# A change to a kernel

A Trainium2 kernel in raw Bass. Each change is traced through the code before it is run; then its result is given, and at the end why.

## The inputs

From the reference program:

~~~python
kernel_name = 'mk_adaln_ffn_d1_seqx_r8_5de5d0'
~~~

The reference program's inputs, by name, type and shape:

~~~text
x: float32 [32, 32, 256]
cond_2048: float32 [32, 256]
L0_cond_ada_w: float32 [256, 1536]
L0_cond_ada_b: float32 [1536]
L0_cond_qkv_w: float32 [256, 6144]
L0_cond_qkv_b: float32 [6144]
L0_cond_out_w: float32 [2048, 256]
L0_cond_out_b: float32 [256]
L0_cond_ffn_w1: float32 [256, 1024]
L0_cond_ffn_b1: float32 [1024]
L0_cond_ffn_w2: float32 [1024, 256]
L0_cond_ffn_b2: float32 [256]
L0_ffn_w1: float32 [1024, 256]
L0_ffn_g1: float32 [256]
L0_ffn_w2: float32 [1024, 256]
L0_ffn_g2: float32 [256]
L0_ffn_w3: float32 [256, 1024]
L0_ffn_g3: float32 [1024]
~~~

## The kernel

This version passes the check below. Parts that the changes do not touch are left out, as marked.

~~~python
from contextlib import ExitStack
import concourse.bass as bass
from concourse import mybir
F32 = mybir.dt.float32
F32R = mybir.dt.float32r
BF16 = mybir.dt.bfloat16
ALU = mybir.AluOpType
ACT = mybir.ActivationFunctionType
AX = mybir.AxisListType
P = 128
LN_EPS = 1e-6
RMS_EPS = 1e-8
# ... lines 13 to 15 left out
TERN_ORDER = (2, 0, 1)
FFN_STEPS = 34
class Count:
    def __init__(self, sem, start=0):
        self.sem, self.start, self.n = sem, start, 0
    def up(self, instruction):
        instruction.then_inc(self.sem, 1)
        self.n += 1
        return self.start + self.n
def adaln_bitffn(nc, x, cond, ada_w, ada_b, qkv_w, qkv_b, out_w, out_b, ffn_w1, ffn_b1, ffn_w2, ffn_b2,
                 w1, g1, w2, g2, w3, g3, out):
    NB, TB, D = x.shape
    T = NB * TB
    NT = T // P
    KD = D // P
# ... lines 31 to 33 left out
    HG = 4
    NG = H // HG
    GC = HG * DH
    MLP = ffn_w1.shape[1]
    MT = MLP // P
    BPT = P // TB
    SM_SCALE = float(DH) ** -0.5
    QT = 2 * P
    NQ = T // QT
    QB = QT // TB
    NPROJ = HG + 2
    HALVES = 2
    HW = GC // HALVES
    MC = MLP // 2
# ... lines 48 to 57 left out
    gate_tiles_d = gate_rows_d.rearrange("(t j) c -> j t c", j=BPT)
    def row(ap1d, n=P):
        return ap1d.rearrange("(a c) -> a c", a=1).broadcast_to([n, ap1d.shape[0]])
    with ExitStack() as ctx:
# ... lines 62 to 65 left out
        ident = sb("ident", [P, P])
# ... lines 67 to 73 left out
        ada_t = sb("ada_t", [P, 4 * KD, NB])
        xin = sb("xin", [P, NT, D])
        x1 = sb("x1", [P, KD, T])
        x1_hi = sb("x1_hi", [P, KD, QT], F32R)
        x1_lo = sb("x1_lo", [P, KD, QT], F32R)
        CH = 2 * KD * HW
        VW = KD * GC
        SLOT = HALVES * CH
# ... lines 82 to 91 left out
        q_t = sb("q_t", [P, HG, QT])
        k_t = sb("k_t", [P, HG, QT])
        v_sb = sb("v_sb", [P, 2, GC])
        scores = sb("scores", [P, 2, HG, TB])
# ... lines 96 to 101 left out
        xa = sb("xa", [P, 2, D])
# ... lines 103 to 111 left out
        bn = sb("bn", [P, NT, 6])
        mv = sb("mv", [P, NT, 2])
        var_eps = sb("var_eps", [P, NT])
        rstd = sb("rstd", [P, NT])
# ... lines 116 to 120 left out
        x2_hi = sb("x2_hi", [P, KD, QT], F32R)
        x2_lo = sb("x2_lo", [P, KD, QT], F32R)
        h_hi = sb("h_hi", [P, MT, QT], F32R)
        h_lo = sb("h_lo", [P, MT, QT], F32R)
# ... lines 125 to 141 left out
        TW = MLP * KD
        work = sb("work", [P, 2 * TW + HG * D])
        bf_work = sb("bf_work", [P, 4 * D])
        hf = work[:, 0:MT * QT].rearrange("p (m t) -> p m t", m=MT)
# ... lines 146 to 148 left out
        xn2 = work[:, 2 * TW:2 * TW + 2 * D].rearrange("p (i d) -> p i d", i=2)
        x2 = work[:, 2 * TW:2 * TW + KD * QT].rearrange("p (k t) -> p k t", k=KD)
# ... lines 151 to 153 left out
        qt_bf = bf_work[:, 2 * D:4 * D].bitcast(BF16).rearrange("p (s j t) -> p s j t", s=2, j=2 * KD)
        hq_bf = bf_work[:, 0:2 * D].bitcast(BF16)
        hqt_bf = bf_work[:, 2 * D:4 * D].bitcast(BF16).rearrange("p (m t) -> p m t", m=MT)
        hsq_dump = work[:, TW + MLP:TW + MLP + 2 * D].bitcast(BF16)
        late_h = w_stage[:, 0:2 * MLP].rearrange("p (i c) -> p i c", i=2)
        late_xa = w_stage[:, 2 * MLP:2 * MLP + 2 * D].rearrange("p (i d) -> p i d", i=2)
        late_dump = w_stage[:, 2 * MLP + 2 * D:2 * MLP + 4 * D].bitcast(BF16)
        late_rows = wo_stage[:, :, :].rearrange("p h d -> p (h d)")
        late_hq = (late_rows[:, 0:2 * D].bitcast(BF16), x1[:, 1, 0:2 * D].bitcast(BF16))
        late_hqt = late_rows[:, 2 * D:4 * D].bitcast(BF16).rearrange("p (m t) -> p m t", m=MT)
        late_weighted = x1
        late_bias = x1[:, 0, 0:2 * D].rearrange("p (i d) -> p i d", i=2)
        assert KD == 2 and T == MLP
        w12_early = w12t[:, :, :, :].rearrange("p i k m -> p (i k m)").bitcast(F32)
        ada_w_sb = work[:, 0:KD * 6 * D].rearrange("p (k c) -> p k c", k=KD)
        tern_stage = [work[:, 0:TW], work[:, TW:2 * TW], w12_early]
        f1_stage = (work[:, 2 * TW:2 * TW + MLP], bf_work[:, 0:MLP])
        f2_stage = work[:, 0:TW]
        xn = bf_work[:, 0:4 * D].rearrange("p (s d) -> p s d", s=4)
        gate_rows = gate1[0:NB, :, :].rearrange("p a b -> p (a b)")
# ... lines 174 to 178 left out
        bank = [ctx.enter_context(nc.psum_tensor(f"bank{i}", [P, 512], F32)) for i in range(8)]
        proj_bank = bank[0:2]
        att_bank = bank[2:4]
        out_bank = bank[4]
        wide_bank = bank[5:7]
        turn_bank = bank[7]
        ffn2_bank = (turn_bank, wide_bank[0])
# ... lines 186 to 192 stand in the diff
        end_z_banks = (proj_bank, wide_bank)
        end_half_bank = (turn_bank, out_bank)
        ident_made = sem("ident_made")
        const_made = sem("const_made")
        ident_bf_made = sem("ident_bf_made")
        cond_in = sem("cond_in")
        bias_in = sem("bias_in")
# ... lines 200 to 269 left out
        var2_ready = sem("var2_ready")
        rstd2_ready = sem("rstd2_ready")
        xn2_ready = sem("xn2_ready")
        x2_turned = sem("x2_turned")
        x2_scaled = sem("x2_scaled")
        x2_ready = sem("x2_ready")
        x2_hi_made = sem("x2_hi_made")
# ... lines 277 to 316 left out
        def _(sp):
# ... lines 318 to 341 left out
            def load_gate(dst, i, Q, done):
                for j in range(BPT):
                    sp.dma_start(dst[j * TB:(j + 1) * TB, :, :],
                                 gate_tiles_d[j, bass.ds(2 * Q, 2), i * D:(i + 1) * D].unsqueeze(0).broadcast_to(
                                     [TB, 2, D])).then_inc(done, 16)
# ... lines 347 to 363 left out
            for dst, src in ((out_b_row[:, :], out_b), (b2_row[:, :], ffn_b2), (g12_row[:, 0, :], g1),
                             (g12_row[:, 1, :], g2)):
                sp.dma_start(dst, row(src)).then_inc(rows_in, 16)
# ... lines 367 to 388 left out
            def store(b, t):
                sp.wait_ge(out_ready, 2 * b + t + 1)
                sp.dma_start(out_d[:, bass.ds(2 * b + t, 1), :], xin[:, bass.ds(2 * b + t, 1), :]).then_inc(out_sent, 16)
# ... lines 392 to 425 left out
        def _(pe):
            def three_pass(dst, pairs, start=True, stop=True, late=None):
# ... lines 428 to 431 left out
                for i, (l, r) in enumerate(seq):
                    if late is not None and i == 2 * len(pairs):
                        pe.wait_ge(late[1], late[2])
                    mm = pe.matmul(dst, l, r, start=start and i == 0, stop=stop and i == len(seq) - 1)
                return mm
            def qk_unit(u, h, first=False, x1_late=None):
# ... lines 438 to 445 left out
                for s in range(2):
                    cols = [slice(c * CH + (s * KD + k) * HW + r * P, c * CH + (s * KD + k) * HW + (r + 1) * P)
                            for k in range(KD)]
                    mm = three_pass(proj_bank[h % 2][:, s * QT:(s + 1) * QT],
                                    [(w_hi[:, cols[k]], w_lo[:, cols[k]], x1_hi[:, k, :], x1_lo[:, k, :])
                                     for k in range(KD)], late=x1_late if s == 0 else None)
                mm.then_inc(projected, 1)
# ... lines 453 to 455 left out
            def v_unit(u, t):
# ... lines 457 to 460 left out
                tok = slice(t * P, (t + 1) * P)
                cols = [slice(SLOT + k * GC, SLOT + (k + 1) * GC) for k in range(KD)]
                three_pass(proj_bank[t][:, :],
                           [(x1_hi[:, k, tok], x1_lo[:, k, tok], w_hi[:, cols[k]], w_lo[:, cols[k]])
                            for k in range(KD)]).then_inc(projected, 1)
            def score(u, t, first=False):
# ... lines 467 to 469 left out
                tok = slice(t * P, (t + 1) * P)
                for h in range(HG):
                    mm = pe.matmul(att_bank[t][:, h * P:(h + 1) * P], q_t[:, h, tok], k_t[:, h, tok],
                                   start=True, stop=True)
                mm.then_inc(scored, 1)
            def attend(u, t):
                pe.wait_ge(v_kept, 2 * u + t + 1)
                pe.wait_ge(probs_turned, BPT * (2 * u + t + 1))
                for h in range(HG):
                    mm = pe.matmul(att_bank[t][:, h * P:(h + 1) * P], v_sb[:, t, h * P:(h + 1) * P],
                                   probs_t[:, t, h, :], start=True, stop=True)
                mm.then_inc(attended, 1)
# ... lines 482 to 492 left out
            for k in range(KD):
                mm = pe.transpose(proj_bank[0][:, k * NB:(k + 1) * NB], cond_rows[:, k * P:(k + 1) * P], ident[0:NB, 0:NB])
            mm.then_inc(turned0, 1)
            def ada_cols(dst, first, loaded):
                for j in range(2 * KD):
                    if j % KD == 0:
                        pe.wait_ge(loaded[j // KD], 16)
                    for k in range(KD):
                        c0 = first + j * P
                        mm = pe.matmul(dst[:, j * NB:(j + 1) * NB], ada_w_sb[:, k, c0:c0 + P], cond_t[:, k, :],
                                       start=(k == 0), stop=(k == KD - 1))
                mm.then_inc(ada_mm, 1)
            def x_turn(Q, slot, dst):
                pe.wait_ge(xn_ready, 2 * (Q + 1))
                for k in range(KD):
                    for j in range(2):
                        mm = pe.transpose(dst[:, k * QT + j * P:k * QT + (j + 1) * P],
                                          xn[:, 2 * slot + j, k * P:(k + 1) * P], ident[:, :])
                mm.then_inc(x_turned, 1)
# ... lines 512 to 514 left out
            pe.transpose(att_bank[0][:, 0:NBIAS], bias_rows, ident[0:NBIAS, 0:NBIAS]).then_inc(turned0, 1)
            side = wide_bank[1]
            def gates():
                pe.wait_ge(ada_made, 2)
                for j, c0 in enumerate((2 * D, 5 * D)):
                    for k in range(KD):
                        mm = pe.matmul(side[0:NB, j * D:(j + 1) * D], cond_t[:, k, :], ada_w_sb[:, k, c0:c0 + D],
                                       start=(k == 0), stop=(k == KD - 1))
                mm.then_inc(gate_mm, 1)
# ... lines 524 to 531 left out
            def tern_turn(p):
# ... lines 533 to 537 left out
                for b in range(2):
                    dst = (wide_bank[0], turn_bank)[b][:, :].bitcast(BF16)
                    for m in range(MT):
                        c0 = b * MLP + m * P if TERN_ORDER[p] == 2 else m * D + b * P
                        src = tern[p % 2][:, c0:c0 + P]
                        mm = pe.transpose(dst[:, m * P:(m + 1) * P], src, ident_bf[:, :])
                    mm.then_inc(tern_turned, 1)
            x_turn(0, 0, turn_bank)
            first_qk_unit(0, 0, first=True)
            for hg in range(NG):
                for h in range(1 if hg == 0 else 0, HG):
                    qk_unit(hg, h, first=(hg == 0))
                if hg == 0:
                    x_turn(1, 1, wide_bank[0])
# ... lines 552 to 573 left out
                    gates()
                elif hg == 1:
                    tern_total(1)
            def x2_turn(b, dst=turn_bank):
                pe.wait_ge(xn2_ready, 2 * b + 2)
                for k in range(KD):
                    for j in range(2):
# ... lines 581 to 589 stand in the diff
                        pe.wait_ge(gelu_done, MT * b + 2 * (pair - 1))
                    cols = slice(m * P, (m + 1) * P)
                    mm = three_pass(banks[pair % 2][:, (m % 2) * QT:(m % 2 + 1) * QT],
                                    [(f1_hi[:, k, cols], f1_lo[:, k, cols], x2_hi[:, k, :], x2_lo[:, k, :])
                                     for k in range(KD)],
                                    late=("rhs", x2_lo_made, b + 1) if m == 0 else None)
                    if m % 2 == 1:
                        mm.then_inc(ffn1_mm, 1)
            def ffn2(b, t):
                pe.wait_ge(h_hi_made, (MT // 2) * (b + 1))
                pe.wait_ge(f2_lo_made, 2)
                pe.wait_ge(x2_scaled, b + 1)
                tok = slice(t * P, (t + 1) * P)
                three_pass(ffn2_bank[t][:, 0:D],
                           [(h_hi[:, m, tok], h_lo[:, m, tok], f2_hi[:, m, :], f2_lo[:, m, :])
                            for m in range(MT)],
                           late=("lhsT", h_lo_made, (MT // 2) * (b + 1)) if t == 0 else None).then_inc(ffn2_mm, 1)
            def end_ffn2(b):
                last = MT // 2 - 1
                for j in range(MT // 2):
                    pe.wait_ge(h_hi_made, (MT // 2) * b + j + 1)
                    for t in range(2):
                        if j == 0 and t == 1:
                            pe.wait_ge(h_ready, 4 * b)
                        tok = slice(t * P, (t + 1) * P)
                        mm = three_pass(end_ffn2_bank[t][:, 0:D],
                                        [(h_hi[:, m, tok], h_lo[:, m, tok], f2_hi[:, m, :], f2_lo[:, m, :])
                                         for m in (2 * j, 2 * j + 1)], start=(j == 0), stop=(j == last),
                                        late=("lhsT", h_lo_made, (MT // 2) * b + j + 1) if t == 0 else None)
                        if j == last:
                            mm.then_inc(ffn2_mm, 1)
            def q_turn(b, t, bank=turn_bank):
# ... lines 622 to 625 left out
                dst = bank[:, t * D:(t + 1) * D].bitcast(BF16)
                for i in range(2):
                    for k in range(KD):
                        mm = pe.transpose(dst[:, (i * KD + k) * P:(i * KD + k + 1) * P],
                                          q_bf[:, t, i, k * P:(k + 1) * P], ident_bf[:, :])
                mm.then_inc(q_turned, 1)
            def z_product(b, t, c, banks=wide_bank, read=None):
# ... lines 633 to 636 left out
                for i in range(2):
                    for k in range(KD):
                        mm = pe.matmul(banks[i][:, :], qt_bf[:, t, i * KD + k, :], w12t[:, i, k, c * MC:(c + 1) * MC],
                                       start=(k == 0), stop=(k == KD - 1))
                mm.then_inc(z_mm, 1)
            def hq_turn(b, t, dst=turn_bank, rows=hq_bf, late=False, first=False):
# ... lines 643 to 652 left out
                for m in range(MT):
                    if first and m == MT // 2:
                        pe.wait_ge(hq_ready, 2 * b + t + 1)
                    mm = pe.transpose(dst[:, :].bitcast(BF16)[:, m * P:(m + 1) * P], rows[:, m * P:(m + 1) * P],
                                      ident_bf[:, :])
                mm.then_inc(hq_turned, 1)
            def last_product(b, t, dst, rows=hqt_bf, part=None):
                pe.wait_ge(hq_kept, 2 * b + t + 1)
                for m in range(MT) if part is None else range(part * MT // 2, (part + 1) * MT // 2):
                    mm = pe.matmul(dst[:, 0:D], rows[:, m, :], w3t[:, m, :], start=(m == 0), stop=(m == MT - 1))
                if part != 0:
                    mm.then_inc(last_mm, 1)
            with pe.Fori(0, NQ - 2) as g:
# ... lines 666 to 675 left out
                x_turn(g + 2, 0, wide_bank[0])
# ... lines 677 to 680 left out
                x2_turn(g)
# ... lines 682 to 687 left out
                ffn1(g)
# ... lines 689 to 720 left out
                last_product(g, 0, wide_bank[0])
# ... lines 722 to 726 left out
                last_product(g, 1, wide_bank[1])
            a, b = NQ - 2, NQ - 1
            for hg in range(NG):
# ... lines 730 to 732 left out
                for h in range(1 if hg == 0 else 0, HG):
                    qk_unit(u, h)
                    if hg == 1 and h == HG - 2:
                        x2_turn(a)
                if hg < NG - 1:
# ... lines 738 to 741 left out
                    if hg == 1:
                        ffn1(a)
# ... lines 744 to 761 left out
            pe.wait_ge(ffn2_read, 2 * b)
            for c in range(2):
                if c == 1:
                    pe.wait_ge(v_kept, 2 * (u + 1))
                z_product(a, 0, c, late_z_banks[c])
                attend(u, c)
            for t in range(2):
                out_proj(u, t, NG - 1)
# ... lines 770 to 777 stand in the diff
            last_product(a, 0, late_last_bank[0], late_hqt)
            q_turn(b, 0, end_q_bank)
            z_product(b, 0, 0, end_z_banks[0])
            pe.wait_ge(ffn2_read, 2 * b + 2)
            pe.wait_ge(hq_kept, 2 * a + 2)
            z_product(b, 0, 1, end_z_banks[1])
            q_turn(b, 1, end_q_bank)
            last_product(a, 1, late_last_bank[1], late_hqt)
# ... lines 786 to 791 left out
            for i in range(2):
# ... lines 793 to 796 left out
                for m in range(MT // 2):
                    c0 = (i * MT // 2 + m) * P
                    mm = pe.transpose(end_half_bank[i][:, 0:D].bitcast(BF16)[:, m * P:(m + 1) * P],
                                      late_hq[0][:, c0:c0 + P], ident_bf[:, :])
                mm.then_inc(hq_turned, 1)
            last_product(b, 0, late_last_bank[0], part=1)
            pe.wait_ge(out_ready, 2 * b)
            for m in range(MT):
# ... lines 805 to 808 left out
                mm = pe.matmul(late_last_bank[1][:, 0:D], late_hqt[:, m, :], w3t[:, m, :], start=(m == 0),
                               stop=(m == MT - 1))
            mm.then_inc(last_mm, 1)
        @block.vector
        def _(dve):
# ... lines 814 to 817 left out
            dve.tensor_copy(ident_bf[:, :], ident[:, :]).then_inc(ident_bf_made, 1)
            def x_stats(i):
                dve.wait_ge(x_in[i], 16)
                for t in (2 * i, 2 * i + 1):
                    n = own.up(dve.bn_stats(bn[:, t, :], xin[:, t, :]))
                for t in (2 * i, 2 * i + 1):
                    after(n)
                    n = own.up(dve.bn_aggr(mv[:, t, :], bn[:, t, :]))
                after(n)
                dve.tensor_scalar(var_eps[:, 2 * i:2 * i + 2], mv[:, 2 * i:2 * i + 2, 1], LN_EPS, None,
                                  ALU.add).then_inc(var_ready, 1)
            def x_norm(Q, slot, col):
                dve.wait_ge(rstd_ready, Q + 1)
                for t in range(2):
                    dve.tensor_scalar(xn[:, 2 * slot + t, :].unsqueeze(1), xin[:, bass.ds(2 * Q + t, 1), :],
                                      mv[:, col + t, 0:1], rstd[:, col + t:col + t + 1], ALU.subtract,
                                      ALU.mult).then_inc(xn_ready, 1)
            def x1_condition(Q, j):
                return ada_t[:, j:j + KD, bass.ds(Q * QB, QB)].unsqueeze(3).broadcast_to([P, KD, QB, TB])
            def x1_place(place):
                return x1[:, :, place * QT:(place + 1) * QT].rearrange("p k (b t) -> p k b t", b=QB)
            def x1_scale(Q, src, place):
                dve.wait_ge(x_turned, Q + 1)
                s4 = src[:, :].rearrange("p (k b t) -> p k b t", k=KD, b=QB)
                dve.tensor_tensor(x1_place(place), s4, x1_condition(Q, KD), ALU.mult).then_inc(x1_scaled, 1)
            def x1_shift(Q, place):
                dve.wait_ge(x1_scaled, Q + 1)
                dve.tensor_tensor(x1_place(place), x1_place(place), x1_condition(Q, 0), ALU.add).then_inc(x1_ready, 1)
            def x1_split(Q, place):
                src = x1[:, :, place * QT:(place + 1) * QT]
                dve.tensor_copy(x1_hi[:, :, :], src).then_inc(x1_hi_made, 1)
                dve.wait_ge(x1_hi_made, Q + 1)
                dve.tensor_tensor(x1_lo[:, :, :], src, x1_hi[:, :, :].bitcast(F32), ALU.subtract).then_inc(x1_lo_made, 1)
            def ada_columns(i, src):
                dve.wait_ge(ada_mm, i + 1)
                dst = ada_t[:, 2 * KD * i:2 * KD * (i + 1), :]
                first = 3 * KD * i
                n = own.up(dve.tensor_tensor(
                    dst, src[:, 0:2 * KD * NB].rearrange("p (j b) -> p j b", j=2 * KD),
                    bias_cols[:, first:first + 2 * KD].unsqueeze(2).broadcast_to([P, 2 * KD, NB]), ALU.add))
                after(n)
                dve.tensor_scalar(dst[:, KD:, :], dst[:, KD:, :], 1.0, None, ALU.add).then_inc(ada_made, 1)
            def split_qk(u, c, first=False):
                s = slice(c * CH, (c + 1) * CH)
# ... lines 862 to 874 left out
            def tern_thresholds(p):
# ... lines 876 to 878 left out
                dve.tensor_scalar(mean, wide_bank[1][:, i:i + 1], 1.0 / (MLP * D), None, ALU.mult).then_inc(abs_read, 1)
                dve.wait_ge(abs_read, p + 1)
                for j, sign in enumerate((ATANH_HALF, -ATANH_HALF)):
                    n = own.up(dve.tensor_scalar(thr[:, i, j:j + 1], mean, RMS_EPS, sign, ALU.add, ALU.mult))
                after(n)
            def tern_ratio():
                n = own.up(dve.tensor_scalar(ratio[:, :, 0], abs_mean[:, :], -1.0, 1.0, ALU.mult, ALU.add))
                after(n)
                n = own.up(dve.reciprocal(ratio[:, :, 1], ratio[:, :, 0]))
                after(n)
                n = own.up(dve.tensor_scalar(ratio[:, :, 0], abs_mean[:, :], 1.0, None, ALU.add))
                after(n)
                dve.tensor_tensor(ratio[:, :, 0], ratio[:, :, 0], ratio[:, :, 1], ALU.mult).then_inc(ratio_ready, 1)
            def tern_make(p):
                i, dst = TERN_ORDER[p], tern[p % 2]
                if p >= 2:
                    dve.wait_ge(tern_turned, 2 * (p - 1))
                n = own.up(dve.tensor_scalar(dst, tern_stage[i], thr[:, i, 1:2], None, ALU.is_lt))
                after(n)
                dve.scalar_tensor_tensor(dst, tern_stage[i], thr[:, i, 0:1], dst, ALU.is_gt,
                                         ALU.subtract).then_inc(tern_ready, 1)
            def keep_v(u, hg, t, first=False):
# ... lines 901 to 903 left out
                dve.tensor_tensor(v_sb[:, t, :], proj_bank[t][:, :], bv_row[:, hg * GC:(hg + 1) * GC],
                                  ALU.add).then_inc(v_kept, 1)
            def softmax_shift(u, t):
                sc = scores[:, t, :, :]
                dve.wait_ge(gathered, BPT * (2 * u + t + 1))
                dve.tensor_reduce(row_max[:, t, :], sc, AX.X, ALU.max).then_inc(max_ready, 1)
                dve.wait_ge(max_ready, 2 * u + t + 1)
                dve.tensor_tensor(sc, sc, row_max[:, t, :].unsqueeze(2).broadcast_to([P, HG, TB]),
                                  ALU.subtract).then_inc(shifted, 1)
            def softmax_norm(u, t):
                sc = scores[:, t, :, :]
                dve.wait_ge(exp_done, 2 * u + t + 1)
                dve.tensor_reduce(row_sum[:, t, :], sc, AX.X, ALU.add).then_inc(sum_ready, 1)
# ... lines 917 to 919 left out
                dve.tensor_tensor(sc, sc, row_rec[:, t, :].unsqueeze(2).broadcast_to([P, HG, TB]),
                                  ALU.mult).then_inc(normed, 1)
                dve.wait_ge(normed, 2 * u + t + 1)
                for j in range(BPT):
                    r = slice(j * TB, (j + 1) * TB)
# ... lines 925 to 930 left out
            def at_low(u, t):
                dve.wait_ge(at_hi_made, 2 * u + t + 1)
                dve.tensor_tensor(at_lo[:, t, :, :], att_bank[t][:, :].rearrange("p (h c) -> p h c", h=HG),
# ... lines 934 to 941 left out
            dve.tensor_copy(bias_cols[:, :], att_bank[0][:, 0:NBIAS]).then_inc(cols_made, 1)
# ... lines 943 to 957 left out
            x1_scale(1, wide_bank[0], 1)
# ... lines 959 to 962 left out
            ada_columns(1, wide_bank[1])
            dve.wait_ge(gate_mm, 1)
            dve.wait_ge(gate_bias_in, 32)
            dve.tensor_tensor(gate_rows, wide_bank[1][0:NB, :], gate_bias, ALU.add).then_inc(gate_rows_made, 1)
# ... lines 967 to 998 left out
            for j in range(2):
                m = slice(j * MT // 2, (j + 1) * MT // 2)
# ... lines 1001 to 1004 left out
            def ffn_after(n):
                dve.wait_ge(ffn_steps, n)
            def residual(b, steps):
                dve.wait_ge(gate1_in, 16 * BPT * (b + 1))
                dve.wait_ge(out_mm, 2 * NG * (b + 1))
                for t in range(2):
                    dve.tensor_tensor(xa[:, t, :], out_bank[:, t * D:(t + 1) * D], out_b_row[:, :], ALU.add).then_inc(
                        out_read, 1)
                for t in range(2):
                    dve.wait_ge(out_read, 2 * b + t + 1)
                    dve.tensor_tensor(xa[:, t, :], xa[:, t, :], gate1[:, t, :], ALU.mult).then_inc(gate1_read, 1)
                for t in range(2):
                    dve.wait_ge(gate1_read, 2 * b + t + 1)
                    xc = xa[:, t:t + 1, :]
                    n = steps.up(dve.tensor_tensor(xc, xc, xin[:, bass.ds(2 * b + t, 1), :], ALU.add))
                for t in range(2):
                    ffn_after(n)
                    n = steps.up(dve.bn_stats(bn[:, t, :], xa[:, t, :]))
                variance(steps, 0, var2_ready)
            def variance(steps, col, made):
                for c in (col, col + 1):
                    n = steps.up(dve.bn_aggr(mv[:, c, :], bn[:, c, :]))
                    ffn_after(n)
                    dve.tensor_scalar(var_eps[:, c:c + 1], mv[:, c, 1:2], LN_EPS, None, ALU.add).then_inc(made, 1)
            def next_x_stats(Q, steps):
                n = None
                for t in range(2):
                    if n is not None:
                        ffn_after(n)
                    n = steps.up(dve.bn_stats(bn[:, 2 + t, :], xin[:, bass.ds(2 * Q + t, 1), :].rearrange(
                        "p a d -> p (a d)")))
                variance(steps, 2, next_var_ready)
            def end_residual(b, steps, xa, product):
                dve.wait_ge(out_mm, 2 * NG * (b + 1))
                for t in range(2):
                    dve.tensor_tensor(product[:, t, :], out_bank[:, t * D:(t + 1) * D], gate1[:, t, :],
                                      ALU.mult).then_inc(out_read, 1)
                dve.wait_ge(end_base_made, 2)
# ... lines 1043 to 1052 stand in the diff
                dve.wait_ge(end_bias_made, 2)
# ... lines 1054 to 1061 stand in the diff
                dve.wait_ge(x2_turned, b + 1)
                def cols(j):
                    return ada_t[:, 2 * KD + j:3 * KD + j, bass.ds(b * QB, QB)].unsqueeze(3).broadcast_to([P, KD, QB, TB])
                d4 = x2.rearrange("p k (b t) -> p k b t", b=QB)
                s4 = src[:, :].rearrange("p (k b t) -> p k b t", k=KD, b=QB)
# ... lines 1067 to 1074 stand in the diff
                dve.tensor_copy(h_hi[:, 2 * j:2 * j + 2, :], hf[:, 2 * j:2 * j + 2, :]).then_inc(h_hi_made, 1)
            def ffn_residual(b, t):
                if t == 0:
                    dve.wait_ge(gate2_in, 16 * BPT * (b + 1))
                dve.wait_ge(ffn2_mm, 2 * b + t + 1)
                dve.tensor_tensor(ffn_tmp, ffn2_bank[t][:, 0:D], b2_row[:, :], ALU.add).then_inc(ffn2_read, 1)
                dve.wait_ge(ffn2_read, 2 * b + t + 1)
                dve.tensor_tensor(ffn_tmp, ffn_tmp, gate2[:, t, :], ALU.mult).then_inc(gate2_read, 1)
                dve.wait_ge(gate2_read, 2 * b + t + 1)
                dve.tensor_tensor(xa[:, t, :], xa[:, t, :], ffn_tmp, ALU.add).then_inc(xc_ready, 1)
                dve.wait_ge(xc_ready, 2 * b + t + 1)
            def quantise_max(b, t, steps, xa=xa):
                xc = xa[:, t, :]
                n = steps.up(dve.tensor_tensor(xg[:, t], xc.unsqueeze(1).broadcast_to([P, 2, D]), g12_row[:, :, :],
                                               ALU.mult))
                dve.wait_ge(sq_ready, 2 * b + t + 1)
                dve.tensor_scalar(mean_sq[:, t:t + 1], sq_sum[:, t:t + 1], 1.0 / D, RMS_EPS, ALU.mult,
                                  ALU.add).then_inc(ms_ready, 1)
                ffn_after(n)
                return steps.up(dve.tensor_reduce(amax[:, t, :], xg[:, t], AX.X, ALU.max, apply_absolute_value=True))
            def quantise_round(b, t, steps, maxima):
                dve.wait_ge(rms_ready, 2 * b + t + 1)
                ffn_after(maxima)
                n = steps.up(dve.tensor_scalar(qmax[:, t, :], amax[:, t, :], rms[:, t:t + 1], QUANT_FLOOR, ALU.mult,
                                               ALU.max))
                ffn_after(n)
                n = steps.up(dve.reciprocal(qrec[:, t, :], qmax[:, t, :]))
                ffn_after(n)
                n = steps.up(dve.tensor_scalar(qscale[:, t, :], qrec[:, t, :], rms[:, t:t + 1], 127.0, ALU.mult,
                                               ALU.mult))
                dve.wait_ge(ln_done, 1)
                steps.up(dve.scalar_tensor_tensor(deq[:, t, :], qmax[:, t, :], 0.5 / 127.0, alpha[:, 0:2], ALU.mult,
                                                  ALU.mult))
                ffn_after(n)
                for i in range(2):
                    dve.tensor_scalar(xg[:, t, i, :], xg[:, t, i, :], qscale[:, t, i:i + 1], ROUND, ALU.mult,
                                      ALU.add).then_inc(q_rounded, 1)
            def hidden(b, t, c, banks=wide_bank, h_sb=h_sb):
                cols = slice(c * MC, (c + 1) * MC)
                dve.wait_ge(silu_done, 4 * b + 2 * t + c + 1)
                dve.scalar_tensor_tensor(h_sb[:, t, cols], banks[1][:, :], deq[:, t, 1:2], swish[:, cols],
                                         ALU.mult, ALU.mult).then_inc(h_ready, 1)
            def hidden_max(b, t, steps, h_sb=h_sb, weighted=None):
                h = h_sb[:, t, :]
                dve.wait_ge(hsq_ready, 2 * b + t + 1)
                dve.tensor_scalar(hmean_sq[:, t:t + 1], hsq_sum[:, t:t + 1], 1.0 / MLP, RMS_EPS, ALU.mult,
                                  ALU.add).then_inc(hms_ready, 1)
                if weighted is None:
                    dve.wait_ge(g3_in, 16)
                    n = steps.up(dve.tensor_tensor(h, h, g3_row[:, :], ALU.mult))
                    ffn_after(n)
                else:
                    dve.wait_ge(h_weighted, weighted)
                return steps.up(dve.tensor_reduce(hamax[:, t:t + 1], h, AX.X, ALU.max, apply_absolute_value=True))
            def hidden_scales(b, t, steps, maximum, signal=None):
                dve.wait_ge(hrms_ready, 2 * b + t + 1)
                ffn_after(maximum)
                n = steps.up(dve.tensor_scalar(hqmax[:, t:t + 1], hamax[:, t:t + 1], hrms[:, t:t + 1], QUANT_FLOOR,
                                               ALU.mult, ALU.max))
                ffn_after(n)
                n = steps.up(dve.reciprocal(hqrec[:, t:t + 1], hqmax[:, t:t + 1]))
                steps.up(dve.tensor_scalar(hdeq[:, t:t + 1], hqmax[:, t:t + 1], 0.5 / 127.0, alpha[:, 2:3], ALU.mult,
                                           ALU.mult))
                ffn_after(n)
                scale = dve.tensor_scalar(hqscale[:, t:t + 1], hqrec[:, t:t + 1], hrms[:, t:t + 1], 127.0, ALU.mult,
                                          ALU.mult)
                if signal is None:
                    return steps.up(scale)
                scale.then_inc(signal, 1)
            def hidden_round(b, t, steps, maximum, h_sb=h_sb):
                h = h_sb[:, t, :]
                ffn_after(hidden_scales(b, t, steps, maximum))
                dve.tensor_scalar(h, h, hqscale[:, t:t + 1], ROUND, ALU.mult, ALU.add).then_inc(hq_rounded, 1)
            def output(b, t, bank):
                tile = xin[:, bass.ds(2 * b + t, 1), :]
                dve.wait_ge(last_mm, 2 * b + t + 1)
                dve.scalar_tensor_tensor(tile, bank[:, 0:D].unsqueeze(1), hdeq[:, t:t + 1], tile,
                                         ALU.mult, ALU.add).then_inc(out_ready, 1)
            with dve.Fori(0, NQ - 2) as g:
# ... lines 1154 to 1174 left out
                for t in range(2):
                    x2_norm(g, t)
                for t in range(2):
                    softmax_norm(u, t)
                x2_scale(g)
                x1_scale(g + 2, wide_bank[0], 0)
                x2_low(g)
# ... lines 1182 to 1228 left out
                for t in range(2):
                    output(g, t, wide_bank[t])
# ... lines 1231 to 1250 left out
            for t in range(2):
                x2_norm(a, t)
# ... lines 1253 to 1255 left out
            x2_scale(a)
            x2_low(a)
# ... lines 1258 to 1294 left out
            softmax_norm(u, 0)
            keep_v(u, 3, 1)
            softmax_norm(u, 1)
            hidden(a, 0, 0, late_z_banks[0], late_h)
            at_low(u, 0)
            hidden(a, 0, 1, late_z_banks[1], late_h)
            at_low(u, 1)
# ... lines 1302 to 1312 stand in the diff
                if j == MT // 2 - 1:
                    hidden_round(a, 1, steps, hidden_max(a, 1, steps, late_h, 2), late_h)
                h_high(b, j)
                dve.wait_ge(h_hi_made, (MT // 2) * b + j + 1)
                dve.tensor_tensor(h_lo[:, m, :], hf[:, m, :], h_hi[:, m, :].bitcast(F32), ALU.subtract).then_inc(h_lo_made, 1)
            end_ffn_residual(b, 0, late_xa)
            quantise_round(b, 0, steps, quantise_max(b, 0, steps, late_xa))
            end_ffn_residual(b, 1, late_xa)
            quantise_round(b, 1, steps, quantise_max(b, 1, steps, late_xa))
# ... lines 1322 to 1329 left out
            half = slice(MC, MLP)
            row, rounded = late_weighted[:, 1, :], h_sb[:, 1, half]
            dve.wait_ge(h_ready, 4 * NQ)
            n = steps.up(dve.tensor_tensor(row[:, half], h_sb[:, 1, half], g3_row[:, half], ALU.mult))
            ffn_after(n)
            maximum = hidden_max(b, 1, steps, late_weighted, 5)
            n = hidden_scales(b, 1, steps, maximum)
            ffn_after(n)
            dve.tensor_scalar(row[:, 0:MC], row[:, 0:MC], hqscale[:, 1:2], ROUND, ALU.mult, ALU.add).then_inc(hq_rounded, 1)
            dve.wait_ge(hsq_ready, 2 * NQ)
            n = steps.up(dve.tensor_scalar(rounded, row[:, half], hqscale[:, 1:2], ROUND, ALU.mult, ALU.add))
            ffn_after(n)
            dve.tensor_scalar(late_hq[0][:, half], rounded, -ROUND, None, ALU.add).then_inc(last_half_ready, 1)
# ... lines 1343 to 1349 left out
        def _(act):
# ... lines 1351 to 1354 left out
            def keep_qk(u, hg, h):
                act.wait_ge(projected, NPROJ * u + h + 1)
                for s, dst in enumerate((q_t, k_t)):
                    c = QKVB + s * H + hg * HG + h
                    act.activation(dst[:, h, :], proj_bank[h % 2][:, s * QT:(s + 1) * QT], ACT.Identity,
                                   bias=bias_cols[:, c:c + 1]).then_inc(qk_kept, 1)
            def gather(u, t):
                act.wait_ge(scored, 2 * u + t + 1)
                src = att_bank[t][:, :].rearrange("p (h c) -> p h c", h=HG)
                for j in range(BPT):
                    r = slice(j * TB, (j + 1) * TB)
                    act.copy(scores[r, t, :, :], src[r, :, r]).then_inc(gathered, 1)
# ... lines 1367 to 1369 left out
            def at_high(u, t):
                act.wait_ge(attended, 2 * u + t + 1)
                act.copy(at_hi[:, t, :, :], att_bank[t][:, :].rearrange("p (h c) -> p h c", h=HG)).then_inc(at_hi_made, 1)
# ... lines 1373 to 1379 left out
            def load_table(function):
                act.activation(table_dump[:, :], ident[:, 0:1], function).then_inc(table_loaded, 1)
            def high_wo(u, first=False):
# ... lines 1383 to 1385 left out
                act.copy(wo_hi[:, :, :], wo_stage[:, :, :]).then_inc(wo_hi_made, 1)
# ... lines 1387 to 1401 left out
            def tern_keep(p):
                i = TERN_ORDER[p]
                for b in range(2):
                    act.wait_ge(tern_turned, 2 * p + b + 1)
                    src = (wide_bank[0], turn_bank)[b][:, :].bitcast(BF16)
                    if i < 2:
                        ins = act.copy(w12t[:, i, b, :], src)
                    else:
                        ins = act.copy(w3t[:, :, b * P:(b + 1) * P], src.rearrange("p (m c) -> p m c", m=MT))
                    ins.then_inc(tern_kept, 1)
            def high_f1(k):
                act.wait_ge(f1_in[k], 16)
                act.copy(f1_hi[:, k, :], f1_stage[k]).then_inc(f1_hi_made, 1)
# ... lines 1415 to 1440 left out
            for j in range(2):
                m = slice(j * MT // 2, (j + 1) * MT // 2)
                act.copy(f2_hi[:, m, :], f2_stage.rearrange("p (m c) -> p m c", m=MT)[:, m, :]).then_inc(f2_hi_made, 1)
            for t in range(2):
                gather(3, t)
            def x2_high(b):
                act.wait_ge(x2_ready, b + 1)
                act.copy(x2_hi[:, :, :], x2).then_inc(x2_hi_made, 1)
            def gelu(b, banks=wide_bank):
                act.wait_ge(f2_lo_made, 2)
                for m in range(MT):
                    act.wait_ge(ffn1_mm, (MT // 2) * b + m // 2 + 1)
                    act.activation(hf[:, m, :], banks[m // 2 % 2][:, (m % 2) * QT:(m % 2 + 1) * QT], ACT.Gelu,
                                   bias=bias_cols[:, B1 + m:B1 + m + 1]).then_inc(gelu_done, 1)
            def square(b, t, xa=xa):
# ... lines 1456 to 1458 left out
                act.activation(sq_dump, xa[:, t, :], ACT.Square, accum_out=sq_sum[:, t:t + 1]).then_inc(sq_ready, 1)
# ... lines 1460 to 1462 left out
            def keep_q(b, t, bank=turn_bank):
                act.wait_ge(q_turned, 2 * b + t + 1)
                act.copy(qt_bf[:, t, :, :], bank[:, t * D:(t + 1) * D].bitcast(BF16).rearrange(
                    "p (j t) -> p j t", j=2 * KD)).then_inc(q_kept, 1)
            def silu(b, t, c, banks=wide_bank):
# ... lines 1468 to 1470 left out
                act.activation(swish[:, c * MC:(c + 1) * MC], banks[0][:, :], ACT.Silu,
# ... lines 1472 to 1483 left out
            def keep_hq(b, t, src=turn_bank, dst=hqt_bf):
# ... lines 1485 to 1487 left out
                act.copy(dst, src[:, :].bitcast(BF16).rearrange("p (m t) -> p m t", m=MT)).then_inc(hq_kept, 1)
            with act.Fori(0, NQ - 2) as g:
# ... lines 1490 to 1503 left out
                x2_high(g)
# ... lines 1505 to 1545 left out
            for hg in range(NG):
                u = NG * b + hg
                keep_and_exponent(u, hg)
                if hg == 1:
                    load_table(ACT.Gelu)
                    x2_high(a)
# ... lines 1552 to 1564 left out
            high_wo(u)
            for c in range(2):
                silu(a, 0, c, late_z_banks[c])
                at_high(u, c)
            convert(a, 1)
            keep_q(a, 1)
            square_hidden(a, 0, late_h, late_dump)
# ... lines 1572 to 1578 stand in the diff
            for t in range(2):
                convert_hidden(a, t, late_h, late_hq[t], shared=False)
            square(b, 0, late_xa)
            keep_hq(a, 0, late_hq_bank[0], late_hqt)
            square(b, 1, late_xa)
            convert(b, 0)
            keep_q(b, 0, end_q_bank)
# ... lines 1586 to 1594 left out
            for c in range(2):
                half = slice(c * MC, (c + 1) * MC)
# ... lines 1597 to 1604 left out
            act.copy(late_hqt[:, 0:MT // 2, :], end_half_bank[0][:, 0:D].bitcast(BF16).rearrange(
                "p (m t) -> p m t", m=MT // 2)).then_inc(hq_kept, 1)
        @block.gpsimd
        def _(pool):
            pool.memset(ident[:, :], 0.0).then_inc(ident_made, 1)
            pool.wait_ge(ident_made, 1)
            pool.affine_select(out=ident[:, :], in_=ident[:, :], compare_op=ALU.not_equal, fill=1.0, base=0,
# ... lines 1612 to 1616 left out
            def inv_sqrt(dst, src, made):
                pool.tensor_tensor(dst, src, minus_half[:, 0:src.shape[1]], ALU.pow).then_inc(made, 1)
            def x_rstd(i):
                pool.wait_ge(var_ready, i + 1)
                inv_sqrt(rstd[:, 2 * i:2 * i + 2], var_eps[:, 2 * i:2 * i + 2], rstd_ready)
            def low_half(u, c):
                s = slice(c * CH, (c + 1) * CH)
# ... lines 1624 to 1654 left out
            def x2_rstd(b):
                pool.wait_ge(var2_ready, 2 * b + 2)
                inv_sqrt(rstd[:, 0:2], var_eps[:, 0:2], rstd2_ready)
            def h_low(b):
                for j in range(MT // 2):
                    m = slice(2 * j, 2 * j + 2)
# ... lines 1661 to 1663 left out
            def rms_of(b, t):
                pool.wait_ge(ms_ready, 2 * b + t + 1)
                inv_sqrt(rms[:, t:t + 1], mean_sq[:, t:t + 1], rms_ready)
            def hidden_rms(b, t):
                pool.wait_ge(hms_ready, 2 * b + t + 1)
                inv_sqrt(hrms[:, t:t + 1], hmean_sq[:, t:t + 1], hrms_ready)
            with pool.Fori(0, NQ - 2) as g:
# ... lines 1671 to 1674 left out
                inv_sqrt(rstd[:, 2:4], var_eps[:, 2:4], rstd_ready)
                low_qk(u + 1)
                low_v(u + 1)
                x2_rstd(g)
# ... lines 1679 to 1693 left out
            for hg in range(NG):
# ... lines 1695 to 1701 left out
                if hg == 0:
                    x2_rstd(a)
            for t in range(2):
                rms_of(a, t)
            out_bias = out_b_row[:, :].unsqueeze(1).broadcast_to([P, 2, D])
            pool.wait_ge(rows_in, 16 * 4)
            pool.wait_ge(gate1_in, 16 * BPT * (b + 1))
            pool.wait_ge(vw_lo, NG * NQ)
            pool.wait_ge(vw_hi, NG * NQ)
            pool.tensor_tensor(late_xa, gate1[:, :, :], out_bias, ALU.mult).then_inc(end_base_made, 1)
# ... lines 1712 to 1718 stand in the diff
            pool.wait_ge(end_bias_made, 1)
            pool.wait_ge(xn2_ready, 2 * b + 2)
            pool.tensor_tensor(late_xa, late_xa, late_bias, ALU.add).then_inc(end_bias_made, 1)
            pool.wait_ge(g3_in, 16)
            for t in range(2):
                pool.wait_ge(hsq_ready, 2 * a + t + 1)
                h = late_h[:, t, :]
                pool.tensor_tensor(h, h, g3_row[:, :], ALU.mult).then_inc(h_weighted, 1)
# ... lines 1727 to 1729 left out
            for t in range(2):
                for c in range(2):
                    if t + c < 2:
                        cols = slice(c * MC, (c + 1) * MC)
                        pool.wait_ge(h_ready, 4 * b + 2 * t + c + 1)
                        pool.tensor_tensor(late_weighted[:, t, cols], h_sb[:, t, cols], g3_row[:, cols],
                                           ALU.mult).then_inc(h_weighted, 1)
                if t == 1:
# ... lines 1738 to 1740 left out
                    pool.tensor_scalar(half, half, hqscale[:, 0:1], ROUND, ALU.mult, ALU.add).then_inc(pool_rounded, 1)
                hidden_rms(b, t)
            half = halves[1]
            pool.tensor_scalar(half, half, hqscale[:, 0:1], ROUND, ALU.mult, ALU.add).then_inc(pool_rounded, 1)
# ... lines 1745 to 1748 left out
def kernel(**inputs):
# ... lines 1750 to 1754 left out
    for name in _INS:
        a = np.ascontiguousarray(inputs[name])
        arrays[f"in_{name}"] = a
        args.append(nc.dram_tensor(f"in_{name}", a.shape, mybir.dt.from_np(a.dtype), kind="ExternalInput").ap())
    shape, dtype = _OUT
    args.append(nc.dram_tensor("out_0", shape, mybir.dt.from_np(np.dtype(dtype)), kind="ExternalOutput").ap())
# ... lines 1761 to 1763 left out
~~~

## The check

Each version is built for the chip and then run in the instruction-level simulator with its race detector on. The run must end, and the outputs must be finite and agree with the reference within bounds. A version can fail by a data race, a semaphore race, a deadlock, NaN or inf, wrong values, a read of memory that it has not written, or a refusal by the build. The simulator fills memory that was never written with NaN and refuses most reads of bytes that still belong to an earlier tile. The race detector takes semaphore waits and drains, with what follows from them, as order. Queue order serves between TensorE's matmuls and transposes, except in the row-tile case below; on another engine it does not order a compute instruction's write after an earlier compute instruction's read, whatever the distance. It also counts as data races, when nothing orders them, two engines on one PSUM bank and 32-partition quadrant, reads included; two matmuls from different row tiles of one tiling mode into one bank and quadrant; and two Pool instructions in which different Q7 cores both read or both write the same 16 partitions, the cores being counted from each operand's start partition. A wait on an engine's compute instruction covers its earlier compute instructions. Most reads of SBUF or PSUM bytes last written under another tensor's name are refused, padding included.

## Change 1, to the kernel above

~~~diff
--- before.py
+++ after.py
@@ -186,7 +186,7 @@
         late_z_banks = (wide_bank, proj_bank)
         late_hq_bank = (turn_bank, wide_bank[1])
         late_last_bank = att_bank
-        end_x2_bank = att_bank[0]
+        end_x2_bank = att_bank
         end_ffn1_bank = (att_bank[1], att_bank[0])
         end_ffn2_bank = (out_bank, wide_bank[0])
         end_q_bank = out_bank
@@ -581,9 +581,14 @@
                         mm = pe.transpose(dst[:, k * QT + j * P:k * QT + (j + 1) * P],
                                           xn2[:, j, k * P:(k + 1) * P], ident[:, :])
                 mm.then_inc(x2_turned, 1)
-            def ffn1(b, banks=wide_bank):
+            def end_x2_turn(b, t, dst):
+                pe.wait_ge(xn2_ready, 2 * b + t + 1)
+                for k in range(KD):
+                    mm = pe.transpose(dst[:, k * P:(k + 1) * P], xn2[:, t, k * P:(k + 1) * P], ident[:, :])
+                mm.then_inc(x2_turned, 1)
+            def ffn1(b, banks=wide_bank, parts=1):
                 pe.wait_ge(f1_lo_made, KD)
-                pe.wait_ge(x2_hi_made, b + 1)
+                pe.wait_ge(x2_hi_made, b + parts)
                 for m in range(MT):
                     pair = m // 2
                     if m % 2 == 0 and pair >= 2:
@@ -770,8 +775,9 @@
             q_turn(a, 1)
             for c in range(2):
                 z_product(a, 1, c, late_z_banks[c], read=c + 1)
-            x2_turn(b, end_x2_bank)
-            ffn1(b, end_ffn1_bank)
+            for t in range(2):
+                end_x2_turn(b, t, end_x2_bank[t])
+            ffn1(b, end_ffn1_bank, 2)
             end_ffn2(b)
             for t in range(2):
                 hq_turn(a, t, late_hq_bank[t], late_hq[t], late=True)
@@ -1043,10 +1049,20 @@
                 for t in range(2):
                     dve.wait_ge(out_read, 2 * b + t + 1)
                     n = steps.up(dve.tensor_tensor(xa[:, t, :], xa[:, t, :], product[:, t, :], ALU.add))
-                for t in range(2):
-                    ffn_after(n)
-                    n = steps.up(dve.bn_stats(bn[:, t, :], xa[:, t, :]))
-                variance(steps, 0, var2_ready)
+                sums = [n - 1, n]
+                stats, means = [], []
+                for t in range(2):
+                    if t == 1:
+                        ffn_after(stats[0])
+                        means.append(steps.up(dve.bn_aggr(mv[:, 0, :], bn[:, 0, :])))
+                    ffn_after(sums[t])
+                    stats.append(steps.up(dve.bn_stats(bn[:, t, :], xa[:, t, :])))
+                for t in range(2):
+                    ffn_after(means[t])
+                    dve.tensor_scalar(var_eps[:, t:t + 1], mv[:, t, 1:2], LN_EPS, None, ALU.add).then_inc(var2_ready, 1)
+                    if t == 0:
+                        ffn_after(stats[1])
+                        means.append(steps.up(dve.bn_aggr(mv[:, 1, :], bn[:, 1, :])))
             def end_ffn_residual(b, t, xa):
                 dve.wait_ge(ffn2_mm, 2 * b + t + 1)
                 dve.tensor_tensor(ffn_tmp, end_ffn2_bank[t][:, 0:D], gate2[:, t, :], ALU.mult).then_inc(ffn2_read, 1)
@@ -1054,8 +1070,8 @@
                 dve.wait_ge(ffn2_read, 2 * b + t + 1)
                 dve.tensor_tensor(xa[:, t, :], xa[:, t, :], ffn_tmp, ALU.add).then_inc(xc_ready, 1)
                 dve.wait_ge(xc_ready, 2 * b + t + 1)
-            def x2_norm(b, t, xa=xa):
-                dve.wait_ge(rstd2_ready, b + 1)
+            def x2_norm(b, t, xa=xa, parts=1):
+                dve.wait_ge(rstd2_ready, b + (t + 1 if parts == 2 else 1))
                 dve.tensor_scalar(xn2[:, t, :], xa[:, t, :], mv[:, t, 0:1], rstd[:, t:t + 1], ALU.subtract,
                                   ALU.mult).then_inc(xn2_ready, 1)
             def x2_scale(b, src=turn_bank):
@@ -1067,8 +1083,20 @@
                 dve.tensor_tensor(d4, s4, cols(KD), ALU.mult).then_inc(x2_scaled, 1)
                 dve.wait_ge(x2_scaled, b + 1)
                 dve.tensor_tensor(d4, d4, cols(0), ALU.add).then_inc(x2_ready, 1)
-            def x2_low(b):
-                dve.wait_ge(x2_hi_made, b + 1)
+            def end_x2_scale(b, src):
+                def cols(j, t):
+                    batches = bass.ds(b * QB + t * BPT, BPT)
+                    return ada_t[:, 2 * KD + j:3 * KD + j, batches].unsqueeze(3).broadcast_to([P, KD, BPT, TB])
+                d4 = [x2[:, :, t * P:(t + 1) * P].rearrange("p k (b t) -> p k b t", b=BPT) for t in range(2)]
+                for t in range(2):
+                    dve.wait_ge(x2_turned, b + t + 1)
+                    s4 = src[t][:, 0:KD * P].rearrange("p (k b t) -> p k b t", k=KD, b=BPT)
+                    dve.tensor_tensor(d4[t], s4, cols(KD, t), ALU.mult).then_inc(x2_scaled, 1)
+                for t in range(2):
+                    dve.wait_ge(x2_scaled, b + t + 1)
+                    dve.tensor_tensor(d4[t], d4[t], cols(0, t), ALU.add).then_inc(x2_ready, 1)
+            def x2_low(b, parts=1):
+                dve.wait_ge(x2_hi_made, b + parts)
                 dve.tensor_tensor(x2_lo[:, :, :], x2, x2_hi[:, :, :].bitcast(F32), ALU.subtract).then_inc(x2_lo_made, 1)
             def h_high(b, j):
                 dve.wait_ge(gelu_done, MT * b + 2 * j + 2)
@@ -1302,11 +1330,11 @@
             quantise_round(a, 1, steps, maxima[1])
             end_residual(b, steps, late_xa, xn2)
             for t in range(2):
-                x2_norm(b, t, late_xa)
+                x2_norm(b, t, late_xa, 2)
+            end_x2_scale(b, end_x2_bank)
             hidden(a, 1, 0, late_z_banks[0], late_h)
-            x2_scale(b, end_x2_bank)
+            x2_low(b, 2)
             hidden(a, 1, 1, late_z_banks[1], late_h)
-            x2_low(b)
             hidden_round(a, 0, steps, hidden_max(a, 0, steps, late_h, 1), late_h)
             for j in range(MT // 2):
                 m = slice(2 * j, 2 * j + 2)
@@ -1572,7 +1600,10 @@
             for c in range(2):
                 silu(a, 1, c, late_z_banks[c])
             load_table(ACT.Gelu)
-            x2_high(b)
+            for t in range(2):
+                act.wait_ge(x2_ready, b + t + 1)
+                tok = slice(t * P, (t + 1) * P)
+                act.copy(x2_hi[:, :, tok], x2[:, :, tok]).then_inc(x2_hi_made, 1)
             square_hidden(a, 1, late_h, late_dump)
             gelu(b, end_ffn1_bank)
             load_table(ACT.Silu)
@@ -1712,7 +1743,9 @@
             low_wo(u)
             pool.wait_ge(end_base_made, 1)
             pool.tensor_tensor(late_xa, late_xa, xin[:, 2 * b:2 * b + 2, :], ALU.add).then_inc(end_base_made, 1)
-            x2_rstd(b)
+            for t in range(2):
+                pool.wait_ge(var2_ready, 2 * b + t + 1)
+                inv_sqrt(rstd[:, t:t + 1], var_eps[:, t:t + 1], rstd2_ready)
             ffn_bias = b2_row[:, :].unsqueeze(1).broadcast_to([P, 2, D])
             pool.wait_ge(gate2_in, 16 * BPT * (b + 1))
             pool.tensor_tensor(late_bias, gate2[:, :, :], ffn_bias, ALU.mult).then_inc(end_bias_made, 1)
~~~

### Trace

1. The diff, hunk by hunk.
 - `end_x2_bank` becomes the pair `att_bank` (bank2, bank3).
 - `end_x2_turn(b, t, dst)` is new: PE waits `xn2_ready` at 2b+t+1, makes two transposes from `xn2[:, t, ...]` into `dst[:, 0:256]` and raises `x2_turned` once per t. `ffn1` gains `parts`, waiting `x2_hi_made` at b+parts.
 - The PE tail calls it for t=0 and t=1, then `ffn1(..., 2)`.
 - `end_residual` unrolls the statistics: `bn`, `mv`, `var_eps`, with `sums`, `stats`, `means`.
 - `x2_norm` gains `parts`, waiting `rstd2_ready` at b+t+1.
 - `end_x2_scale` is new: for each t, it writes half of `x2`, waiting `x2_turned` at b+t+1. `x2_low` gains `parts`.
 - The DVE tail moves `end_x2_scale` ahead of `hidden(a, 1, 0)` and `x2_low(b, 2)` ahead of `hidden(a, 1, 1)`.
 - ACT copies `x2_hi` in two token halves. Pool makes `rstd` in two columns.

2. Sizes. `assert KD == 2` gives D = 256, and QT = 2*P = 256. With a = NQ-2 and b = NQ-1, the loop and block a raise `x2_turned` once each per block, b times in all before the tail, as do `x2_scaled`, `x2_ready`, `x2_hi_made` and `rstd2_ready`. `xn2_ready` and `var2_ready` stand at 2b. The tail then gives the single counters two increments, b+1 and b+2. These bases agree with the old waits of b+1.

3. Statistics. Do the list indices hold? First loop, t=0: `stats[0]` after `sums[0]` = n-1, the first add. At t=1: wait `stats[0]`, `means[0]` appended, then `stats[1]` after `sums[1]`. Second loop, t=0: wait `means[0]`, write `var_eps[:, 0:1]`, raise `var2_ready` to 2b+1; then wait `stats[1]` and append `means[1]`. At t=1: wait `means[1]`, raise 2b+2. Every `bn` and `mv` read is preceded by a wait on its writer, so this closes with `ffn_after(means[t])`.

4. Pool and `rstd`. Pool waits `var2_ready` at 2b+1 and 2b+2, writes one column each, and raises `rstd2_ready` to b+1 and b+2. DVE `x2_norm` waits b+1 for t=0 and b+2 for t=1. DVE's earlier reads of `rstd[:, 0:2]` in block a precede the `var2_ready` increments in its own stream, so the increment covers them. No cycle is seen here: Pool's first wait needs only DVE's first variance.

5. PSUM banks. Does the turn into `att_bank[1]` meet an old reader? `at_low(u, 1)` on DVE reads it before `x2_norm`, and the ACT `at_high(u, 1)` is waited for by `at_low` through `at_hi_made`. PE waits `xn2_ready`, raised by a later DVE instruction, so both readers are covered. While PE writes bank3 for t=1, DVE reads bank2 for t=0; these are different banks. `ffn1` starts in `att_bank[1]` only after `x2_hi_made` b+2, which follows `x2_ready` b+2, which follows both DVE reads. Banks are clean.

6. SBUF addresses of `xn2` and `x2`. Both views are cut from `work` at the same place:
 - `xn2 = work[:, 2 * TW:2 * TW + 2 * D].rearrange("p (i d) -> p i d", i=2)`
 - `x2 = work[:, 2 * TW:2 * TW + KD * QT].rearrange("p (k t) -> p k t", k=KD)`

 Relative to 2*TW, `xn2[:, 0, :]` is columns 0:256 and `xn2[:, 1, :]` is 256:512. `x2[:, k, tok]` with tok = t*128:(t+1)*128 is k*256 + t*128 onward. So half t=0 of `x2` is columns 0:128 and 256:384, and half t=1 is 128:256 and 384:512. Each half of `x2` straddles both tiles of `xn2`. The question is whether the t=0 write into 256:384 is held back until PE has read `xn2[:, 1, 0:128]`.

7. Trace of that pair. DVE, t=0: `dve.wait_ge(x2_turned, b + t + 1)` is a wait for b+1. With b counted before the tail, it is met by the first `end_x2_turn`, which reads columns 0:256 only. DVE then issues `dve.tensor_tensor(d4[t], s4, cols(KD, t), ALU.mult)` with `d4[0]` covering 0:128 and 256:384.
 PE, t=1: `pe.wait_ge(xn2_ready, 2 * b + t + 1)` is 2b+2, raised by `x2_norm(b, 1)`. Its k=0 transpose reads `xn2[:, 1, 0:128]`, columns 256:384. Its completion is x2_turned = b+2, which DVE awaits only at the t=1 multiply, after the t=0 one.
 Nothing carries an order from the t=1 transposes to the t=0 multiply. The first turn's increment is earlier on PE and covers only what precedes it. In the other direction PE waits for nothing raised by the t=0 multiply. The two accesses are a PE read and a DVE write of the same 128 fp32 columns in all partitions, unordered.

8. Could an unseen line supply the order? The bodies of `end_x2_turn` and `end_x2_scale` are printed whole in the diff, and the PE and DVE calls stand adjacent in it: the two turns run in a loop with nothing between, and `end_x2_scale` follows directly after the two norms. The old form waited for all four transposes by a single `x2_turned` increment before any overwrite; that protection has been split away. The Trainium skill's overview states that the engines run in parallel and synchronise only through semaphores, so no queue order helps.

9. The t=1 multiply for comparison: it waits b+2, after both turns, and writes 128:256 and 384:512, so it is safe. The shift for t=0 comes later, behind the t=1 multiply's wait, and is safe too.

10. Remaining places. ACT reads `x2[:, :, tok]` after `x2_ready` b+t+1; the t=1 shift on DVE touches other columns. `x2_hi` is overwritten only after PE turns that follow `ffn1(a)`. `x2_low` waits b+2. Pool's `late_bias` add waits `xn2_ready` 2b+2. Broadcast shapes [128, 2, BPT, TB] match on both sides. No wait lacks an increment, so no hang is seen.

11. Weighing. One fault stands: the t=0 scale overwrites columns 256:384 of the shared region while PE may still be transposing `xn2[:, 1, :]` from there. Values may also be damaged if the write lands first, but the missing order exists on every schedule, and the detector reports it before any comparison. The forecast is a data race.

Verdict before the run: it fails with a data race (chance of passing: 4 in 100).

### Result

The version failed with a data race.

~~~text
RaceCondition: Single-core race (core 0)
WRITE(work) without proper synchronization with prior op WRITE(work) which is DVE instruction #678, but this WRITE is only synchronized with DVE instructions through #677.
Prior Instruction I-3981 : DVE TensorScalarPtr wait:S[rstd2_ready]>=5 out=[dt.float32@work_set+4352:[[5120, 128], [1, 256]]] in=[dt.float32@w_stage_set+2304:[[3072, 128], [1, 256]], dt.float32@mv_set+2:[[16, 128], [1, 1]], dt.float32@rstd_set+1:[[8, 128], [1, 1]]] op0=AluOpType.subtract reverse0=False op1=AluOpType.mult reverse1=False apply_transpose=False is_tensor_scalar_addr=False is_scalar_tensor_tensor=False is_tensor_tensor_scan=False negate_second_output=False  update:S[xn2_ready]++1
Current Instruction I-3983 : DVE TensorTensor wait:S[x2_turned]>=4 out=[dt.float32@work_set+4096:[[5120, 128], [256, 2], [1, 128]]] in=[dt.float32@bank2_set:[[512, 128], [1, 256]], dt.float32@ada_t_set+216:[[256, 128], [32, 2], [1, 4], [0, 32]]] op=AluOpType.mult  update:S[x2_scaled]++1
~~~

## Trying a fix

Steps 6 and 7 found it. The message names DVE's own `x2_norm(b, 1)`, I-3981, as the earlier writer of `work` 4352:4608; I-3983, the t=0 scale, rewrites 4352:4480 after awaiting only `x2_turned` 4. Laying each `x2` half exactly over `xn2[:, t, :]` keeps the split.

~~~diff
--- before.py
+++ after.py
@@ -1088,5 +1088,5 @@
                     batches = bass.ds(b * QB + t * BPT, BPT)
                     return ada_t[:, 2 * KD + j:3 * KD + j, batches].unsqueeze(3).broadcast_to([P, KD, BPT, TB])
-                d4 = [x2[:, :, t * P:(t + 1) * P].rearrange("p k (b t) -> p k b t", b=BPT) for t in range(2)]
+                d4 = [xn2[:, t, :].rearrange("p (k b t) -> p k b t", k=KD, b=BPT) for t in range(2)]
                 for t in range(2):
                     dve.wait_ge(x2_turned, b + t + 1)
@@ -1098,5 +1098,10 @@
             def x2_low(b, parts=1):
                 dve.wait_ge(x2_hi_made, b + parts)
-                dve.tensor_tensor(x2_lo[:, :, :], x2, x2_hi[:, :, :].bitcast(F32), ALU.subtract).then_inc(x2_lo_made, 1)
+                lo, src, hi = x2_lo[:, :, :], x2, x2_hi[:, :, :].bitcast(F32)
+                if parts == 2:
+                    lo = lo.rearrange("p k (t c) -> p k t c", t=2)
+                    src = xn2.rearrange("p t (k c) -> p k t c", k=KD)
+                    hi = hi.rearrange("p k (t c) -> p k t c", t=2)
+                dve.tensor_tensor(lo, src, hi, ALU.subtract).then_inc(x2_lo_made, 1)
             def h_high(b, j):
                 dve.wait_ge(gelu_done, MT * b + 2 * j + 2)
@@ -1604,5 +1609,5 @@
                 act.wait_ge(x2_ready, b + t + 1)
                 tok = slice(t * P, (t + 1) * P)
-                act.copy(x2_hi[:, :, tok], x2[:, :, tok]).then_inc(x2_hi_made, 1)
+                act.copy(x2_hi[:, :, tok], xn2[:, t, :].rearrange("p (k c) -> p k c", k=KD)).then_inc(x2_hi_made, 1)
             square_hidden(a, 1, late_h, late_dump)
             gelu(b, end_ffn1_bank)
~~~

The t=0 scale now writes 4096:4352, whose norm and transposes `x2_turned` b+1 covers; the t=1 scale writes 4352:4608 behind b+2. Both readers, the ACT copies and `x2_low`, follow the new layout, and `x2_hi` and `x2_lo` keep theirs. No count or space changes. The risks are a refused four-dimensional view in `x2_low` and a second race among left-out lines; both look small beside the closed fault. Chance of passing: 87 in 100.

The patched version passed the check.

The pass confirms that with each `x2` half laid over its own `xn2[:, t, :]`, the waits at b+1 and b+2 suffice; no chip ran it. The patch cures the fault by removing the overlap between the t=0 scale and the second norm and turn. It adds no wait and gives up no part of the change, only one common layout for `x2`. The three hunks passed together; none was run alone. The printed `x2_scale` waits for whole turns and needs no mending.

## Why change 1 failed

A write over shared bytes needs an order after the earlier write and after every earlier read of them. A count on PE carries only PE's work up to it and what PE had awaited by then: the first `end_x2_turn` waits `xn2_ready` at 2b+1, one norm. Before change 1, `x2_turn` waited 2b+2 and raised `x2_turned` once, after all four transposes. The Trainium skill's overview calls unsynchronised access by parallel engines a real hazard, so the PE read could be harmed on a chip (not run).

The trace in hindsight. The forecast was right. Step 6 decided it with the columns of each half, and step 7 followed `x2_turned` at b+1 to the first turn. The trace named the second turn's PE read as the other party; the message names the write by `x2_norm(b, 1)`, a pair that the trace did not list and that the same wait leaves unordered. The PE pair is not shown by the message, and the patched version lacks it too, since the t=0 write stays within `xn2[:, 0, :]`. The failing run stopped at this race. The second norm, which waits for `rstd2_ready` 5, had already run, so the statistics and `rstd` of steps 3 and 4 came before the stop; the later parts of steps 5 and 10 were not tested. The patched version keeps their statistics, banks and both ACT copies of `x2_hi`, reading the new layout, and its pass supports them; step 10's word on earlier readers of `x2_hi` rests partly on left-out lines.

To carry over. When one whole-tile handshake is split into parts and the output is written over the input's buffer in another layout, intersect each part's output columns with every input part, and check that its wait covers the writer and the reader of all it touches.
